# Image-text embedding, attention and capacity-limited top-two mixture-of-experts layer

A Trainium2 kernel in raw Bass, and a series of changes to it. Each change is traced through the code, then its result is given.

After an embedding phase, the kernel pipelines two image pairs and sixteen text pairs: in step `s` it projects pair `s`, attends pair `s - 1`, runs output projection and routing for pair `s - 2`, and assigns expert slots to pair `s - 3`. Each compute engine walks the slots `k` of a step in its own program order, and the engines meet through counting semaphores such as `ond`, `ate`, `cud` and `cpd`. In PSUM, `ops` holds the attention output and the text counts; `po` holds the output projection, the router products and the image counts, and `poh` is the fp16 view of `po`'s bank. TensorE writes these banks, and VectorE and ScalarE copy them out. GpSimd scatters the routed rows to `xg_d`, and a last phase runs the experts and adds their rows into `out`.

## The inputs

The reference program's inputs, by name, type and shape:

~~~text
x: float32 [32, 3, 64, 64]
txt: float32 [32, 128, 192]
L0_tok_ln_gamma: float32 [3840]
L0_tok_ln_beta: float32 [3840]
L0_tok_W: float32 [3840, 192]
L0_tok_b: float32 [192]
L0_attn_W_Q: float32 [12, 192, 64]
L0_attn_W_K: float32 [12, 192, 64]
L0_attn_W_V: float32 [12, 192, 64]
L0_attn_W_O: float32 [768, 192]
L0_ffn_Wr: float32 [192, 8]
L0_ffn_w1: float32 [8, 192, 768]
L0_ffn_b1: float32 [8, 768]
L0_ffn_w2: float32 [8, 768, 192]
L0_ffn_b2: float32 [8, 192]
~~~

## The kernel

This version passes the check below. Parts that the changes do not touch are left out, as marked.

~~~python
from contextlib import ExitStack
import concourse.bass as bass
from concourse import mybir
F32 = mybir.dt.float32
F16 = mybir.dt.float16
BF16 = mybir.dt.bfloat16
I32 = mybir.dt.int32
U32 = mybir.dt.uint32
ALU = mybir.AluOpType
ACT = mybir.ActivationFunctionType
X = mybir.AxisListType.X
P = 128
EPS = 1e-5
D = 192
NI, IT, TT = 32, 16, 128
SEQ = IT + TT
TOK = NI * SEQ
H, DH = 12, 64
HD = H * DH
NE, FF = 8, 768
CAP = int(TOK / NE * 1.5)
WC, EC, TC, ROW = D, D + 2, D + 3, D + 4
XP = 18
WS = 64.0
QS = 8.0
RS = 1024.0
NPAIR_A = 2
NPAIR = NPAIR_A + NI // 2
UNITS = 8
KB = [[(0, 0, 128)], [(128, 0, 64), (0, 64, 64)], [(64, 0, 128)]]
BLK = [P] * (CAP // P) + ([CAP % P] if CAP % P else [])
NB = len(BLK)
FB = CAP // P
HALF = CAP // 2
def head_of(pos):
    g, r = divmod(pos, 3)
    return 6 * (g // 2) + g % 2 + 2 * r
def build(nc, x, txt, gam, bet, wemb, bemb, wq, wk, wv, wo, wr, w1, b1, w2, b2, out):
    himg_d = nc.dram_tensor("himg_d", (NI * IT, D), F32, kind="Internal").ap()
    vimg_d = nc.dram_tensor("vimg_d", (NI * IT, 2, HD), F16, kind="Internal").ap()
    xg_d = nc.dram_tensor("xg_d", (NE * CAP, ROW), I32, kind="Internal").ap()
    with ExitStack() as ctx:
        def sb(name, shape, dt, c=ctx):
            return c.enter_context(nc.sbuf_tensor(name, shape, dt))
        def sem(name):
            return ctx.enter_context(nc.semaphore(name))
        def ps(name, shape, dt):
            return ctx.enter_context(nc.psum_tensor(name, shape, dt))
# ... lines 49 to 123 left out
        def load192(eng, dst, src, s):
            n = 0
            for b, parts in enumerate(KB):
                for r, p0, k in parts:
                    eng.dma_start(dst(b, p0, k), src(r, k)).then_inc(s, 16)
                    n += 1
            return n
        SPLITS = [(0, 0), (1, 1), (2, 0), (3, 1)]
        LDW = [16 * 6, 16 * 12, 16 * 6, 16 * (12 + 4)]
        def split_hi(a, n, what, place):
            a.wait_ge(ld_w[n], LDW[n])
            if what < 3:
                a.activation(wqkvh[:, what, 0:HD], stage[:, place, 0:HD], ACT.Copy, scale=QS)
                a.activation(wqkvh[:, what, HD:3 * HD], stage[:, place, HD:3 * HD], ACT.Copy, scale=WS).then_inc(sp_hi, 1)
            else:
                a.activation(wrh[:, :, :], wr32[:, :, :], ACT.Copy, scale=RS)
                a.activation(woh[:, :, :], stage[:, place, 0:6 * D].rearrange("p (c n) -> p c n", n=D),
                             ACT.Copy, scale=WS).then_inc(sp_hi, 1)
        def split_lo(v, n, what, place):
            v.wait_ge(ld_w[n], LDW[n])
            v.wait_ge(sp_hi, n + 1)
            if what < 2:
                v.scalar_tensor_tensor(wqkvl[:, what, 0:HD], stage[:, place, 0:HD], QS, wqkvh[:, what, 0:HD],
                                       ALU.mult, ALU.subtract)
                v.scalar_tensor_tensor(wqkvl[:, what, HD:3 * HD], stage[:, place, HD:3 * HD], WS,
                                       wqkvh[:, what, HD:3 * HD], ALU.mult, ALU.subtract).then_inc(sp_lo, 1)
            elif what == 3:
                v.scalar_tensor_tensor(wrl[:, :, :], wr32[:, 0:2, :], RS, wrh[:, 0:2, :], ALU.mult, ALU.subtract)
                v.scalar_tensor_tensor(wol[:, :, :], stage[:, place, 0:6 * D].rearrange("p (c n) -> p c n", n=D), WS,
                                       woh[:, :, :], ALU.mult, ALU.subtract).then_inc(sp_lo, 1)
        def evac_t(eng, w, odd):
            for q in range(odd, 8, 2):
                n = min(8, 60 - 8 * q)
                eng.wait_ge(e_tp, 8 * w + q + 1)
                if w and q == odd:
                    eng.wait_ge(e_ps, w)
                dst = tte[:, 8 * q:8 * q + n, :]
                src = ptp[odd][:, 0:n * P].rearrange("p (n q) -> p n q", n=n)
                if odd:
                    eng.tensor_copy(dst, src).then_inc(e_td, 1)
                else:
                    eng.activation(dst, src, ACT.Copy).then_inc(e_ta, 1)
        OFF = [(1, 1), (1, 0), (1, 2), (0, 1), (2, 1)]
        with nc.Block() as block:
# ... lines 168 to 211 left out
            def _(g):
                g.memset(ident[:, :], 0.0).then_inc(c_set, 1)
                g.memset(identb[:, :], 0.0).then_inc(c_set, 1)
                g.memset(maskt[:, :, :], 0.0).then_inc(c_set, 1)
                g.memset(maski[:, :, :], 0.0).then_inc(c_set, 1)
                g.memset(tri[:, :], 1.0).then_inc(c_set, 1)
                g.memset(ones[:, :], 1.0).then_inc(c_set, 1)
                g.memset(rowmask[:, :, :], 1.0).then_inc(c_set, 1)
                g.memset(seli[:, :], 1.0).then_inc(c_set, 1)
                g.memset(zrow[:, :, :], 0).then_inc(c_set, 1)
# ... lines 222 to 237 left out
                g.iota(iota8[:, :], pattern=[[1, NE]], base=0, channel_multiplier=0,
                       allow_small_or_imprecise_dtypes=True).then_inc(c_set, 1)
                g.iota(zid, pattern=[[P, NB], [1, 1]], base=TOK, channel_multiplier=1).then_inc(c_set, 1)
                g.wait_ge(c_set, 21)
# ... lines 242 to 262 left out
                for w in range(4):
                    g.wait_ge(e_nx, w + 1)
                    g.wait_ge(e_hi, w + 1)
                    if w >= 2:
                        g.wait_ge(e_tp, 8 * (w - 1))
                    g.tensor_tensor(nxl[:, w % 2], nx[:, :, :, :].rearrange("p s r c -> p s (r c)"), nxh[:, w % 2], ALU.subtract).then_inc(e_lo, 1)
                g.wait_ge(pref, 16 * (2 * NE + 2))
            @block.scalar
            def _(a):
                for n, (what, place) in enumerate(SPLITS[:2]):
                    split_hi(a, n, what, place)
                for h in range(2):
                    a.wait_ge(e_wg, 2 + h)
                    a.activation(weh[:, 15 * h:15 * h + 15, :], wg[:, 15 * h:15 * h + 15, :], ACT.Copy).then_inc(e_wh, 1)
                for w in range(4):
                    a.wait_ge(e_nx, w + 1)
                    if w >= 2:
                        a.wait_ge(e_tp, 8 * (w - 1))
                    a.activation(nxh[:, w % 2], nx[:, :, :, :].rearrange("p s r c -> p s (r c)"), ACT.Copy).then_inc(e_hi, 1)
                    if w >= 1:
                        evac_t(a, w - 1, 0)
# ... lines 284 to 287 left out
            def _(v):
# ... lines 289 to 308 left out
                for h in range(2):
                    v.wait_ge(e_wh, h + 1)
                    v.tensor_tensor(wel[:, 15 * h:15 * h + 15, :], wg[:, 15 * h:15 * h + 15, :],
                                    weh[:, 15 * h:15 * h + 15, :], ALU.subtract).then_inc(e_wl, 1)
                v.wait_ge(e_beta, 1)
                v.tensor_tensor(cb[:, :], po[:, 0:D], bb[:, :], ALU.add).then_inc(ec, 1)
                v.wait_ge(e_beta, 2)
                v.tensor_copy(b1t[:, :], pj[0][:, 0:NE * 6])
                v.wait_ge(e_rs, 1)
                def window(w):
                    if w:
                        v.wait_ge(e_lo, w)
                        v.wait_ge(e_hi, w)
                    rows = pad[:, :, :, 16 * w:16 * w + 16].rearrange("p c r w -> p (c r) w")
                    shifted = bass.AP(tensor=rows.tensor, offset=rows.offset, ap=[rows.ap[0], [1, 3], rows.ap[1], rows.ap[2]])
                    v.tensor_scalar(nx[:, :, :, :], shifted, emv[:, w, 0:1], ers[:, w:w + 1],
                                    ALU.subtract, ALU.mult).then_inc(e_nx, 1)
                window(0)
                window(1)
                for w in range(4):
# ... lines 329 to 334 left out
                    v.wait_ge(ec, 13)
                    v.scalar_tensor_tensor(him[:, w, :], ops[:, 0:D], 1.0 / WS, cb[:, :], ALU.mult, ALU.add).then_inc(e_him, 1)
            @block.tensor
            def _(pe):
# ... lines 339 to 412 left out
        sm = sb("sm", [P, 8], F32, att)
        pk = sb("pk", [P, 2, 2], F32, att)
        ix = sb("ix", [P, 2, 2], F32, att)
        oh = sb("oh", [P, 2, 2, NE], F32, att)
        ma = sb("ma", [P, 4, NE], F16, att)
        mb = sb("mb", [P, 4, NE], F16, att)
        c4 = sb("c4", [P, 4 * NE], F32, att)
        pos = sb("pos", [P, 2, NE], F32, att)
        ohp = sb("ohp", [P, 2, 2, NE], F32, att)
        pk2 = sb("pk2", [P, 2, 2], F32, att)
        sl = sb("sl", [P, 2, 2], F32, att)
        ov = sb("ov", [P, 2, 2], F32, att)
        sli = sb("sli", [P, 2, 2], I32, att)
# ... lines 426 to 447 left out
        S = {n: sem(n) for n in names}
        def isb(p):
            return not isinstance(p, int) or p >= NPAIR_A
        def wait(eng, name, v):
            if isinstance(v, int) and v <= 0:
                return
            eng.wait_ge(S[name], v)
            if eng is nc.sync and not isinstance(v, int):
                fixed(eng)
        def fixed(eng):
            eng.nop(nofuse=True)
        class Chain:
            def __init__(self, name):
                self.name, self.n = name, 0
            def done(self, ins):
                ins.then_inc(S[self.name], 1)
                self.n = self.n + 1
                return ins
            def here(self, eng):
                eng.wait_ge(S[self.name], self.n)
        SLOTS = 11
        LAG_T, LAG_V = 2, 3
        def unit(u):
            return u // 4, u % 4
        def step_pe(pe, s, par, pre, pro, attn, post, place):
# ... lines 473 to 493 left out
            def transpose_x(p):
                wait(pe, "x16r", p + 1)
                wait(pe, "pjl", 10 * pp + 9)
                for j in range(2):
                    for b in range(3):
                        mm = pe.transpose(pjh[0][:, (3 * j + b) * P:(3 * j + b + 1) * P],
                                          x16[:, apar, j, b * P:(b + 1) * P], ident[:, :])
                mm.then_inc(S["xtp"], 1)
            for k in range(SLOTS):
# ... lines 503 to 533 left out
                        pe.transpose(bank[:, r * P:(r + 1) * P], ph[:, u % 2, r, :], ident[:, :])
                        mm = pe.transpose(bank[:, (3 + r) * P:(4 + r) * P], pl[:, u % 2, r, :], ident[:, :])
                    if isb(pa):
                        mm = pe.transpose(bank[:, 6 * P:7 * P], pi[:, u % 2, :, :, :].rearrange("p r t c -> p (r t c)"),
                                          ident[:, :])
                    mm.then_inc(S["ptd"], 1)
                if place and k == (1 if isb(s - 3) else 0):
                    count_pe(pe, s - 3)
                if post:
                    post_pe(pe, k, pq, 1 - apar)
                if attn and LAG_V <= k:
                    u = k - LAG_V
                    j, g = unit(u)
                    wait(pe, "ptv" if u % 2 else "pta", 4 * pa + u // 2 + 1)
                    if u % 2 == 0:
                        wait(pe, "ond", 4 * pa + u // 2)
                    if u == 0 and place:
                        wait(pe, "cpd", s - 2)
                    if u == 0 and isb(pa):
                        wait(pe, "vil", 16 * 12 * (pa - 1))
                    z = u % 2 * 192
                    if isb(pa):
                        for w in range(2):
                            mm = pe.matmul(ops[:, z:z + 192], pt[:, u % 2, 6, :],
# ... lines 558 to 565 left out
                                       stop=st or r == 2)
                    mm.then_inc(S["pvd"], 1)
        TERMS = [(0, 0, 0), (0, 1, 1), (0, 2, 2), (1, 0, 0), (1, 1, 1)]
        def post_pe(pe, k, p, par):
            if k < 4:
                j, z = divmod(k, 2)
                if k == 0:
                    wait(pe, "dld", p)
                    if isinstance(p, int) and 0 < p < 3:
                        wait(pe, "cpd", p)
                else:
                    wait(pe, "ate", 4 * p + k)
                wait(pe, "asl", 4 * p + 2 * j + 2)
                for c in range(6):
                    mm = pe.transpose(poh[:, c * P:(c + 1) * P], a16[:, par, j, z, c * P:(c + 1) * P], ident[:, :])
                mm.then_inc(S["atp"], 1)
            if k == 4:
                wait(pe, "ate", 4 * p + 4)
                for j in range(2):
                    n = 0
                    for c in range(6):
                        for z, w in ((0, woh), (0, wol), (1, woh)):
                            mm = pe.matmul(po[:, j * D:(j + 1) * D], at[:, j, z, c, :], w[:, c, :], start=n == 0, stop=n == 17)
                            n += 1
                mm.then_inc(S["wod"], 1)
            if k == 8:
                wait(pe, "h1d", p + 1)
                wait(pe, "l2l", p + 1)
                for j in range(2):
                    for b in range(3):
                        mm = pe.transpose(poh[:, (3 * j + b) * P:(3 * j + b + 1) * P], x2_of(p)[:, j, b * P:(b + 1) * P], ident[:, :])
                mm.then_inc(S["x2p"], 1)
            if k == 9:
                wait(pe, "x2e", p + 1)
                for j in range(2):
                    for n, (w, b, e) in enumerate(TERMS):
                        mm = pe.matmul(po[:, j * NE:(j + 1) * NE], x2t[:, e, j * P:(j + 1) * P], (wrh, wrl)[w][:, b, :],
                                       start=n == 0, stop=n == 4)
                mm.then_inc(S["rtd"], 1)
        def count_pe(pe, p):
            wait(pe, "mhd", p + 1)
            if isb(p):
                wait(pe, "ond", 4 * (min(p + 2, NPAIR) if isinstance(p, int) else p + 2))
                cc = ops[:, 384:416]
                pe.matmul(cc, tri[:, :], ma[:, :, :].rearrange("p a e -> p (a e)"), start=True, stop=False)
                mm = pe.matmul(cc, ones[:, :], mb[:, :, :].rearrange("p a e -> p (a e)"), start=False, stop=True)
            elif p == 0:
                mm = pe.matmul(po[:, 0:NE], ident[:, :], mimg[:, 0, :], start=True, stop=True)
            else:
                im = mimg[:, :, :].rearrange("p t e -> p (t e)")
                pe.matmul(po[:, 0:32], tri[:, :], im, start=True, stop=True)
                for q in range(8):
                    mm = pe.matmul(po[:, 32 * (q + 1):32 * (q + 2)], rowmask[:, q, :], im, start=True, stop=True)
            mm.then_inc(S["cud"], 1)
        def step_dve(v, ch, s, par, pre, pro, attn, post, place):
            pp, pa, pq, pr = s, s - 1, s - 2, s - 3
            apar = 1 - par
            def norm(b):
                j, hb = divmod(b, 2)
                wait(v, "pvd", 8 * pa + 2 * b + 2)
                wait(v, "exd", 8 * pa + 2 * b + 2)
                wait(v, "asl", 4 * pa + b - 1)
                wait(v, "ond", 4 * pa + b)
                v.reciprocal(ri[:, :], rs[:, j, 2 * hb:2 * hb + 2, :].rearrange("p g r -> p (g r)")).then_inc(S["rid"], 1)
                wait(v, "rid", 4 * pa + b + 1)
                v.tensor_tensor(a32[:, b % 2, :, :], ops[:, 0:384].rearrange("p (h d) -> p h d", h=6),
                                ri[:, :].unsqueeze(2).broadcast_to((P, 6, DH)), ALU.mult).then_inc(S["ond"], 1)
            for k in range(SLOTS + 1):
                if attn and k < UNITS:
# ... lines 635 to 637 left out
                    v.tensor_reduce(nm[:, k % 2, :], sps[k % 2][:, 0:3 * SEQ].rearrange("p (r c) -> p r c", r=3)[:, :, lo:SEQ],
                                    X, ALU.max, negate=True).then_inc(S["mxd"], 1)
                if attn and 1 <= k <= UNITS:
                    u = k - 1
                    wait(v, "exd", 8 * pa + u + 1)
                    wait(v, "ptd", 8 * pa + u - 1)
                    v.tensor_copy(ph[:, u % 2, :, :], p32[:, u % 2, :, IT:SEQ]).then_inc(S["phd"], 1)
                    if isb(pa):
                        v.tensor_copy(pi[:, u % 2, 0:3, 0, :], p32[:, u % 2, :, 0:IT]).then_inc(S["phi"], 1)
                if attn and k >= 5 and k % 2 == 1:
                    norm((k - 5) // 2)
                if pro and k < 10:
                    n = k
                    wait(v, "pjh", 10 * pp + n + 1)
                    bank = pj[k % 2]
                    if k < 6:
                        v.scalar_tensor_tensor(qk[:, par, 1, n, :, :, IT:SEQ], bank[:, :].rearrange("p (t j c) -> p t j c", t=2, j=2),
                                               1.0 / WS, qk[:, par, 0, n, :, :, IT:SEQ], ALU.mult, ALU.subtract).then_inc(S["pjl"], 1)
                    else:
                        j, hf = divmod(k - 6, 2)
                        v.scalar_tensor_tensor(v16[:, par, j, 1, hf * 384:(hf + 1) * 384], bank[:, 0:384], 1.0 / WS,
                                               v16[:, par, j, 0, hf * 384:(hf + 1) * 384], ALU.mult, ALU.subtract).then_inc(S["pjl"], 1)
                if attn and LAG_T <= k < LAG_T + UNITS and k % 2 == 1:
                    u = k - LAG_T
# ... lines 662 to 670 left out
                    ch.here(v)
                    fixed(v)
                    for j in range(2):
                        v.bn_aggr(mv[:, j, :], bst[:, j, :]).then_inc(S["stat"], 1)
                if pre and k == 4:
                    scaled(v, hin[:, (par + 1) % 2], mv, rstd, xn, s + 1, "rst", "x16r", "xna")
                if place and k == (2 if isb(pr) else 0):
                    place_dve(v, ch, pr)
                if post and k < SLOTS:
                    post_dve(v, ch, k, pq)
        def evac_pt(f, pa, u):
            n = 7 if isb(pa) else 6
            return f(pt[:, u % 2, 0:n, :], ptp[u % 2][:, 0:n * P].rearrange("p (n c) -> p n c", n=n))
        def post_dve(v, ch, k, p):
            B = isb(p)
            if k < 4:
                j, z = divmod(k, 2)
                wait(v, "atp", 4 * p + k + 1)
                v.tensor_copy(at[:, j, z, :, :], poh[:, 0:6 * P].rearrange("p (c q) -> p c q", c=6)).then_inc(S["ate"], 1)
            if k == 5:
                wait(v, "wod", p + 1)
                wait(v, "hres_ld", 16 * (p + 1))
                wait(v, "outd", 32 * p)
                wait(v, "l2n", 2 * p)
                v.scalar_tensor_tensor(h1[:, :, :], po[:, 0:2 * D].rearrange("p (j n) -> p j n", j=2), 1.0 / WS, hres[:, p_par(p), :, :],
                                       ALU.mult, ALU.add).then_inc(S["h1d"], 1)
                wait(v, "h1d", p + 1)
                for j in range(2):
                    ch.done(v.bn_stats(bst2[:, j, :], h1[:, j, :]))
                ch.here(v)
                fixed(v)
                for j in range(2):
                    v.bn_aggr(mv2[:, j, :], bst2[:, j, :]).then_inc(S["st2"], 1)
            if k == 6:
                scaled(v, h1, mv2, rstd2, xn2, p, "l2r", "l2l", "l2n")
            if k == 9:
                wait(v, "rtd", p + 1)
                wait(v, "erd", p)
                ch.done(v.tensor_scalar(lg[:, :, :], po[:, 0:2 * NE].rearrange("p (j e) -> p j e", j=2), 1.0 / RS, None, ALU.mult))
                ch.here(v)
                fixed(v)
                for j in range(2):
# ... lines 713 to 715 left out
                for j in range(2):
                    ch.done(v.max_index(mi[:, j, :], mx[:, j, :], lg[:, j, :]))
                v.tensor_tensor(dl[:, :, :], mx[:, :, :], mx[:, :, 0:1].broadcast_to((P, 2, 8)), ALU.subtract).then_inc(S["dld"], 1)
                ch.here(v)
                t0 = 2 * p if not B else None
# ... lines 721 to 727 left out
                if B:
                    wait(v, "cud", p)
                    ch.done(v.tensor_tensor(ma[:, 0:2, :], oht[:, :, 0, :], oht[:, :, 1, :], ALU.add))
                    ch.here(v)
                    ch.done(v.tensor_copy(mb[:, 1:3, :], ma[:, 0:1, :].broadcast_to((P, 2, NE))))
                    v.tensor_tensor(mb[:, 3, :], ma[:, 0, :], ma[:, 1, :], ALU.add).then_inc(S["mhd"], 1)
                    ch.here(v)
                else:
                    v.tensor_tensor(mimg[:, t0:t0 + 2, :], oht[:, :, 0, :], oht[:, :, 1, :], ALU.add).then_inc(S["mhd"], 1)
            if k == 10:
                wait(v, "erd", p + 1)
                ch.done(v.tensor_reduce(sm[:, 0:2], exr[:, :, :], X, ALU.add))
                ch.here(v)
                ch.done(v.reciprocal(sm[:, 2:4], sm[:, 0:2]))
                ch.here(v)
                ch.done(v.tensor_tensor(pk[:, :, :], exr[:, :, 0:2], sm[:, 2:4].unsqueeze(2).broadcast_to((P, 2, 2)), ALU.mult))
# ... lines 744 to 751 left out
                ch.done(v.tensor_tensor(r_[:, :, WC:WC + 2].bitcast(F32), pk[:, :, :], sm[:, 6:8].unsqueeze(2).broadcast_to((P, 2, 2)), ALU.mult))
                ch.done(v.tensor_copy(r_[:, :, EC].bitcast(F32), (ix[:, :, 0] if B else iximg[:, 2 * p:2 * p + 2, 0])))
                if B:
                    ch.done(v.tensor_copy(r_[:, :, TC], tid[:, :]))
                    ch.here(v)
                    ch.done(v.tensor_scalar(tid[:, :], tid[:, :], float(2 * SEQ), None, ALU.add))
        def place_dve(v, ch, p):
            wait(v, "cud", p + 1)
            if isb(p):
                v.tensor_copy(c4[:, :], ops[:, 384:416]).then_inc(S["cpd"], 1)
                wait(v, "cpd", p + 1)
                b0 = 2 * (p - 2)
                cur = tb[:, bass.ds(b0 * NE, NE)].unsqueeze(1).broadcast_to((P, 2, NE))
                cc = c4[:, :].rearrange("p (a e) -> p a e", a=4)
                ch.done(v.tensor_tensor(pos[:, :, :], cc[:, 0:2, :], cur, ALU.add))
                ch.done(v.tensor_tensor(tb[:, bass.ds((b0 + 1) * NE, 2 * NE)].rearrange("p (a e) -> p a e", a=2), cc[:, 2:4, :], cur, ALU.add))
                ch.here(v)
                ch.done(v.tensor_tensor(pos[:, :, :], pos[:, :, :],
                                        ipre[:, bass.ds(b0 * NE, 2 * NE)].rearrange("p (a e) -> p a e", a=2), ALU.add))
                ch.here(v)
                slots(v, ch, ohp[:, :, :, :], oh[:, :, :, :], pos[:, :, :], pk2[:, :, :], sl[:, :, :], ov[:, :, :],
                      ix[:, :, :], sli[:, :, :], 2, "sld", p)
            elif p == 0:
                v.tensor_copy(cimg[:, 0, :], po[:, 0:NE]).then_inc(S["cpd"], 1)
            else:
                wait(v, "cpd", 1)
                ch.done(v.tensor_copy(ipre[:, :].rearrange("p (t j e) -> p t j e", t=4, j=8),
                                      po[:, 32:288].rearrange("p (j t e) -> p t j e", j=8, t=4)))
                ch.here(v)
                v.tensor_copy(cimg[:, :, :], po[:, 0:32].rearrange("p (t e) -> p t e", t=4)).then_inc(S["cpd"], 1)
                wait(v, "cpd", 2)
                ip = ipre[:, :].rearrange("p (t j e) -> p t j e", t=4, j=8)
                for t in range(1, 4):
                    tot = ipre[:, (8 * t - 1) * NE:8 * t * NE]
                    ch.here(v)
                    ch.done(v.tensor_tensor(cimg[:, t, :], cimg[:, t, :], tot, ALU.add))
                    i = v.tensor_tensor(ip[:, t], ip[:, t], tot.unsqueeze(1).broadcast_to((P, 8, NE)), ALU.add)
                    if t < 3:
                        ch.done(i)
                    else:
                        i.then_inc(S["sld"], 2)
        def slots(v, ch, ohp_, oh_, pos_, pk_, sl_, ov_, ix_, sli_, n, name, p, also=lambda: None):
            ch.done(v.tensor_tensor(ohp_, oh_, pos_.unsqueeze(2).broadcast_to((P, n, 2, NE)), ALU.mult))
            ch.here(v)
            ch.done(v.tensor_reduce(pk_, ohp_, X, ALU.add))
            ch.here(v)
            ch.done(v.scalar_tensor_tensor(sl_, ix_, float(CAP), pk_, ALU.mult, ALU.add))
            ch.done(v.tensor_scalar(ov_, pk_, float(CAP), 65536.0, ALU.is_ge, ALU.mult))
            also()
            ch.here(v)
            if p is not None:
                wait(v, "dsp", 64 * (p - 2))
            v.tensor_tensor(sli_, sl_, ov_, ALU.add).then_inc(S[name], 1)
        def p_par(p):
            return PAR[0]
        PAR = [0]
        def step_act(a, s, par, pre, pro, attn, post, place):
            pp, pa, pq = s, s - 1, s - 2
            for k in range(SLOTS + 1):
# ... lines 811 to 821 left out
                if pre and k == 10:
                    wait(a, "xtp", s + 2)
                    a.activation(xt[:, 1 - par, :, :].rearrange("p b (j c) -> p j b c", j=2),
                                 pjh[0][:, 0:6 * P].rearrange("p (j b c) -> p j b c", j=2, b=3), ACT.Copy).then_inc(S["xte"], 1)
                if pro and k < 10:
                    n = k
# ... lines 828 to 836 left out
                    if k < 6:
                        a.activation(qk[:, par, 0, n, :, :, IT:SEQ], bank[:, :].rearrange("p (t j c) -> p t j c", t=2, j=2),
                                     ACT.Copy, scale=1.0 / WS).then_inc(S["pjh"], 1)
                    else:
                        j, hf = divmod(k - 6, 2)
                        a.activation(v16[:, par, j, 0, hf * 384:(hf + 1) * 384], bank[:, 0:384], ACT.Copy,
                                     scale=1.0 / WS).then_inc(S["pjh"], 1)
                if attn and LAG_T <= k < LAG_T + UNITS and k % 2 == 0:
                    u = k - LAG_T
                    wait(a, "ptd", 8 * pa + u + 1)
                    wait(a, "pvd", 8 * pa + u - 1)
                    evac_pt(lambda o, i: a.activation(o, i, ACT.Copy), pa, u).then_inc(S["pta"], 1)
                if attn and k >= 5 and k % 2 == 1:
                    b = (k - 5) // 2
                    j, hb = divmod(b, 2)
                    wait(a, "ond", 4 * pa + b + 1)
                    if b == 0:
                        wait(a, "atp", 4 * (pa - 1))
                    a.activation(a16[:, 1 - par, j, 0, hb * 384:(hb + 1) * 384].rearrange("p (h d) -> p h d", h=6),
                                 a32[:, b % 2, :, :], ACT.Copy).then_inc(S["ash"], 1)
                if pre and k == 5:
                    wait(a, "xna", 2 * (s + 1) + 2)
                    wait(a, "xtp", s)
                    a.activation(x16[:, 1 - par, :, 0:D], xn[:, :, :], ACT.Copy).then_inc(S["xnh"], 1)
                if post:
                    p = pq
                    if k == 6:
                        wait(a, "l2n", 2 * p + 2)
                        if isb(p):
                            wait(a, "dsp", 64 * (p - 3))
                        a.activation(x2_of(p)[:, :, 0:D], xn2[:, :, :], ACT.Copy).then_inc(S["l2h"], 1)
                    if k == 8:
                        wait(a, "x2p", p + 1)
                        a.activation(x2t[:, :, :].rearrange("p b (j c) -> p j b c", j=2),
                                     poh[:, 0:6 * P].rearrange("p (j b c) -> p j b c", j=2, b=3), ACT.Copy).then_inc(S["x2e"], 1)
                    if k == 9:
                        wait(a, "dld", p + 1)
                        a.activation(exr[:, :, :], dl[:, :, :], ACT.Exp).then_inc(S["erd"], 1)
        def inv_std(g, c, rstd_, mv_, var, name, p):
            wait(g, var, 2 * p + 2)
            fixed(g)
            c.done(g.tensor_scalar(rstd_, mv_[:, :, 1], EPS, None, ALU.add))
            c.here(g)
            g.tensor_tensor(rstd_, rstd_, halfc[:, 0:2], ALU.pow).then_inc(S[name], 1)
        def scaled(v, h_, mv_, rstd_, xn_, p, inv, split, name):
            wait(v, inv, p + 1)
            wait(v, split, p)
            fixed(v)
            for j in range(2):
                v.tensor_scalar(xn_[:, j, :], h_[:, j, :], mv_[:, j, 0:1], rstd_[:, j:j + 1], ALU.subtract, ALU.mult).then_inc(S[name], 1)
        def x2_of(p):
            return (rows[:, PAR[0], :, 0:D] if isb(p) else rimg[:, 2 * p:2 * p + 2, 0:D]).bitcast(F16)
        def step_pool(g, c, s, par, pre, pro, attn, post, place):
            pp, pa, pq, pr = s, s - 1, s - 2, s - 3
            apar = 1 - par
            def split_a(b):
                j, hb = divmod(b, 2)
                wait(g, "ash", 4 * pa + b + 1)
                dst = [a16[:, apar, j, z, hb * 384:(hb + 1) * 384].rearrange("p (h d) -> p h d", h=6) for z in range(2)]
                g.tensor_tensor(dst[1], a32[:, b % 2, :, :], dst[0], ALU.subtract).then_inc(S["asl"], 1)
            for k in range(SLOTS + 1):
                if pro and isb(pp) and k == 0:
# ... lines 899 to 904 left out
                if attn and 1 <= k <= UNITS:
                    u = k - 1
                    wait(g, "phd", 8 * pa + u + 1)
                    if isb(pa):
                        wait(g, "phi", 8 * (pa - 2) + u + 1)
                        g.tensor_tensor(pi[:, u % 2, 0:3, 1, :], p32[:, u % 2, :, 0:IT], pi[:, u % 2, 0:3, 0, :], ALU.subtract).then_inc(S["pli"], 1)
                        wait(g, "pli", 8 * (pa - 2) + u + 1)
                    g.tensor_tensor(pl[:, u % 2, :, :], p32[:, u % 2, :, IT:SEQ], ph[:, u % 2, :, :], ALU.subtract).then_inc(S["pll"], 1)
                if place and isb(pr) and 3 <= k <= 6:
                    j, kk = divmod(k - 3, 2)
                    if k == 3:
                        wait(g, "sld", pr + 1)
                    fixed(g)
                    g.indirect_dma_start(xg_d, bass.IndirectOffsetOnAxis(ap=sli[:, j, kk:kk + 1], axis=0),
                                         rows[:, apar, j, :], None, bounds_check=NE * CAP - 1, oob_is_err=False).then_inc(S["dsp"], 16)
                if attn and k >= 5 and k % 2 == 1:
                    split_a((k - 5) // 2)
                if pre and k == 3:
                    inv_std(g, c, rstd[:, :], mv, "stat", "rst", s + 1)
                if post and k == 5:
                    inv_std(g, c, rstd2[:, :], mv2, "st2", "l2r", pq)
                if post and k == 6:
                    wait(g, "l2h", pq + 1)
                    x_ = x2_of(pq)
                    g.tensor_tensor(x_[:, :, D:2 * D], xn2[:, :, :], x_[:, :, 0:D], ALU.subtract).then_inc(S["l2l"], 1)
                if pre and k == 7:
                    x_ = x16[:, (par + 1) % 2]
                    wait(g, "xnh", s + 2)
                    g.tensor_tensor(x_[:, :, D:2 * D], xn[:, :, :], x_[:, :, 0:D], ALU.subtract).then_inc(S["x16r"], 1)
                if pro and not isb(pp) and k == 8:
                    wait(g, "pjl", 10 * pp + 6)
                    g.tensor_copy(kimg[:, :, :, 256 * pp:256 * (pp + 1)].rearrange("p z m (j c) -> p z m j c", j=2),
                                  qk[:, par, :, :, 1, :, IT:SEQ]).then_inc(S["kcp"], 1)
        def h_of(p):
            if isb(p):
                return txt[bass.ds(2 * (p - 2), 2)].rearrange("t p n -> p t n")
            return himg_d[256 * p:256 * (p + 1)].rearrange("(t p) n -> p t n", t=2)
        out_i = out[0:TOK, :].rearrange("(b s) n -> b s n", s=SEQ)
        def step_sp(sp, s, par, pre, pro, attn, post, place):
            pp, pa, pq = s, s - 1, s - 2
            if pre:
# ... lines 946 to 980 left out
        def stages(s):
            return dict(pre=0 <= s + 1 < NPAIR, pro=0 <= s < NPAIR, attn=0 <= s - 1 < NPAIR, post=0 <= s - 2 < NPAIR,
                        place=0 <= s - 3 < NPAIR)
# ... lines 984 to 1014 left out
        def finish_pool(g, c):
            g.wait_ge(S["init"], 2)
            for t in range(4):
                for kk in range(2):
                    g.indirect_dma_start(xg_d, bass.IndirectOffsetOnAxis(ap=slia[:, t, kk:kk + 1], axis=0), rimg[:, t, :], None,
                                         bounds_check=NE * CAP - 1, oob_is_err=False).then_inc(S["dsp"], 16)
            g.wait_ge(S["dsp"], 64 * (NPAIR - NPAIR_A + 2))
        with nc.Block() as block:
            @block.sync
            def _(sp):
                sp.wait_ge(S["init"], 1)
                run(sp, lambda s, par, st: step_sp(sp, s, par, **st))
                sp.wait_ge(S["outd"], 32 * NPAIR)
            @block.gpsimd
            def _(g):
# ... lines 1030 to 1042 left out
            def _(a):
                run(a, lambda s, par, st: step_act(a, s, par, **st))
            @block.vector
            def _(v):
                ch = Chain("chain")
                v.wait_ge(S["init"], 1)
                run(v, lambda s, par, st: step_dve(v, ch, s, par, **st), ch)
                finish_dve(v, ch)
            @block.tensor
            def _(pe):
                run(pe, lambda s, par, st: step_pe(pe, s, par, **st))
# ... lines 1054 to 1072 left out
        NX = (NB + 1) // 2
        NQ = 12
        F2AT = {0: 0, 2: 1, 4: 2, 6: 3, 8: 4, 9: 5, 11: 6}
        PREP0 = 7
        def m_sp(sp, t, par, prep, one, two):
            if prep:
# ... lines 1079 to 1084 left out
                for b, parts in enumerate(KB):
                    for r, p0, k in parts:
                        sp.dma_start(stage[p0:p0 + k, place, b * FF:(b + 1) * FF], w1[e, r:r + k, :].rearrange("o r n -> (o r) n")).then_inc(S["w1d"], 16)
                wait(sp, "xld", 32 * n)
                wait(sp, "gtp", NX * (n - 1))
                wait(sp, "sel", 2 * (n - 1))
                sp.dma_start(xg[:, place, 0:FB, :], xg_d[bass.ds(n * CAP, FB * P), :].rearrange("(b p) n -> p b n", p=P)).then_inc(S["xld"], 16)
                sp.dma_start(xg[0:CAP - FB * P, place, FB, :], xg_d[bass.ds(n * CAP + FB * P, CAP - FB * P), :]).then_inc(S["xld"], 16)
                wait(sp, "w2d", 16 * n)
                wait(sp, "w2ld", n - 1)
# ... lines 1095 to 1097 left out
                wait(sp, "y1d", NB * (n - 1))
                sp.dma_start(b2s[:, place, :], b2[e].broadcast_to((P, D))).then_inc(S["b2d"], 16)
        def m_pe(pe, t, par, prep, one, two):
            def rows_t(q):
                if q == 0:
                    wait(pe, "xld", 32 * (t + 2))
                wait(pe, "gte", NX * (t + 1) + q - 1)
                for b in range(2 * q, min(2 * q + 2, NB)):
                    for c in range(3):
                        o = xtb[q % 2][:, ((b % 2) * 3 + c) * P:((b % 2) * 3 + c) * P + BLK[b]]
                        mm = pe.transpose(o, xg[0:BLK[b], 1 - par, b, c * DH:(c + 1) * DH].bitcast(F16), ident[0:BLK[b], 0:BLK[b]])
                mm.then_inc(S["gtp"], 1)
# ... lines 1110 to 1137 left out
        def m_act(a, t, par, prep, one, two):
            def w1_hi():
                wait(a, "w1d", 16 * 4 * (t + 2))
                wait(a, "f1d", NQ * t)
                a.activation(w1h[:, 1 - par, :, :], stage[:, 1 - par, 0:3 * FF].rearrange("p (b n) -> p b n", b=3), ACT.Copy,
                             scale=WS).then_inc(S["w1hd"], 1)
            for q in range(NQ):
                if one:
# ... lines 1146 to 1153 left out
                    wait(a, "gld", NQ * t + q + 1)
                    a.activation(h16[:, par, 0, m, hf * HALF:(hf + 1) * HALF], g32[:, q % 2, :], ACT.Copy).then_inc(S["hhd"], 1)
                if one and q == 1:
                    wait(a, "w2d", 16 * (t + 1))
# ... lines 1158 to 1162 left out
                if two and q in F2AT:
# ... lines 1164 to 1166 left out
                    if u == 0:
                        wait(a, "sel", 2 * (tt + 1))
                        wait(a, "add", 16 * NB * tt)
                    a.activation(y2[0:n, u, :], y1[0:n, u % 2, :], ACT.Copy, scale=wsel[0:n, 1 - par, 2, u:u + 1]).then_inc(S["y2d"], 1)
            if prep and not one:
                w1_hi()
        def m_dve(v, ch, t, par, prep, one, two):
            def w1_lo():
                wait(v, "w1hd", t + 2)
                v.scalar_tensor_tensor(w1l[:, 1 - par, :, :], stage[:, 1 - par, 0:2 * FF].rearrange("p (b n) -> p b n", b=2), WS,
                                       w1h[:, 1 - par, 0:2, :], ALU.mult, ALU.subtract).then_inc(S["w1ld"], 1)
            def rows_e(q):
                wait(v, "gtp", NX * (t + 1) + q + 1)
                for b in range(2 * q, min(2 * q + 2, NB)):
                    i = v.tensor_copy(xgt[:, 1 - par, :, b * P:b * P + BLK[b]],
                                      xtb[q % 2][:, (b % 2) * 3 * P:((b % 2) * 3 + 3) * P].rearrange("p (c n) -> p c n", c=3)[:, :, 0:BLK[b]])
                i.then_inc(S["gte"], 1)
            def choose():
                wait(v, "xld", 32 * (t + 1))
                wait(v, "add", 16 * NB * (t - 1))
                x_ = xg[:, par]
                wt = [x_[:, :, WC + z].bitcast(F32) for z in range(2)]
                fixed(v)
                for z, op in ((0, ALU.is_equal), (1, ALU.not_equal)):
                    ch.done(v.scalar_tensor_tensor(wsel[:, par, z, :], x_[:, :, EC].bitcast(F32), iota8[:, bass.ds(t, 1)],
                                                   wt[z], op, ALU.mult))
                v.tensor_copy(tok[:, par, :, 0], x_[:, :, TC]).then_inc(S["sel"], 1)
                ch.here(v)
                v.tensor_tensor(wsel[:, par, 2, :], wsel[:, par, 0, :], wsel[:, par, 1, :], ALU.add).then_inc(S["sel"], 1)
# ... lines 1196 to 1224 left out
        def m_pool(g, t, par, prep, one, two):
            if two:
                tt = t - 1
                for u, n in enumerate(BLK):
                    wait(g, "y2d", NB * tt + u + 1)
                    if u == 0:
                        wait(g, "sel", 2 * (tt + 1))
                        wait(g, "add", 16 * NB * tt)
                    fixed(g)
                    g.indirect_dma_start(out, bass.IndirectOffsetOnAxis(ap=tok[0:n, 1 - par, u, :], axis=0),
                                         y2[0:n, u, :], None, compute_op=ALU.add).then_inc(S["add"], 16)
# ... lines 1236 to 1251 left out
            def _(sp):
                steps(sp, lambda *a: m_sp(sp, *a))
                sp.wait_ge(S["add"], 16 * NB * NE)
            @block.gpsimd
            def _(g):
                steps(g, lambda *a: m_pool(g, *a))
            @block.scalar
            def _(a):
                steps(a, lambda *b: m_act(a, *b))
            @block.vector
            def _(v):
                v.memset(xg[:, :, FB, :], 0).then_inc(S["xgz"], 1)
                ch = Chain("mchain")
                steps(v, lambda *a: m_dve(v, ch, *a), ch)
            @block.tensor
            def _(pe):
                steps(pe, lambda *a: m_pe(pe, *a))
INS = ["x", "txt", "L0_tok_ln_gamma", "L0_tok_ln_beta", "L0_tok_W", "L0_tok_b", "L0_attn_W_Q", "L0_attn_W_K", "L0_attn_W_V",
       "L0_attn_W_O", "L0_ffn_Wr", "L0_ffn_w1", "L0_ffn_b1", "L0_ffn_w2", "L0_ffn_b2"]
def kernel(**inputs):
# ... lines 1272 to 1276 left out
    for name in INS:
        a = np.ascontiguousarray(inputs[name])
        arrays[f"in_{name}"] = a
        args.append(nc.dram_tensor(f"in_{name}", a.shape, mybir.dt.from_np(a.dtype), kind="ExternalInput").ap())
    out = nc.dram_tensor("out", (TOK + CAP, D), F32, kind="ExternalOutput").ap()
# ... lines 1282 to 1285 left out
~~~

## The check

Each version is built for the chip and then run in the instruction-level simulator with its race detector on. The run must end, and the outputs must be finite and agree with the reference within bounds. A version can fail by a data race (a PSUM bank conflict among them), a semaphore race, a deadlock, NaN or inf, wrong values, a read of memory that it has not written, or a refusal by the build. The simulator fills memory that was never written with NaN and refuses most reads of bytes that still belong to an earlier tile.

## Change 1, to the kernel above

~~~diff
--- before.py
+++ after.py
@@ -605,7 +605,7 @@
         def count_pe(pe, p):
             wait(pe, "mhd", p + 1)
             if isb(p):
-                wait(pe, "ond", 4 * (min(p + 2, NPAIR) if isinstance(p, int) else p + 2))
+                wait(pe, "ond", 4 * (p + 2))
                 cc = ops[:, 384:416]
                 pe.matmul(cc, tri[:, :], ma[:, :, :].rearrange("p a e -> p (a e)"), start=True, stop=False)
                 mm = pe.matmul(cc, ones[:, :], mb[:, :, :].rearrange("p a e -> p (a e)"), start=False, stop=True)
@@ -646,6 +646,8 @@
                         v.tensor_copy(pi[:, u % 2, 0:3, 0, :], p32[:, u % 2, :, 0:IT]).then_inc(S["phi"], 1)
                 if attn and k >= 5 and k % 2 == 1:
                     norm((k - 5) // 2)
+                if place and k == 0:
+                    place_dve(v, ch, pr)
                 if pro and k < 10:
                     n = k
                     wait(v, "pjh", 10 * pp + n + 1)
@@ -674,8 +676,6 @@
                         v.bn_aggr(mv[:, j, :], bst[:, j, :]).then_inc(S["stat"], 1)
                 if pre and k == 4:
                     scaled(v, hin[:, (par + 1) % 2], mv, rstd, xn, s + 1, "rst", "x16r", "xna")
-                if place and k == (2 if isb(pr) else 0):
-                    place_dve(v, ch, pr)
                 if post and k < SLOTS:
                     post_dve(v, ch, k, pq)
         def evac_pt(f, pa, u):
@@ -683,11 +683,7 @@
             return f(pt[:, u % 2, 0:n, :], ptp[u % 2][:, 0:n * P].rearrange("p (n c) -> p n c", n=n))
         def post_dve(v, ch, k, p):
             B = isb(p)
-            if k < 4:
-                j, z = divmod(k, 2)
-                wait(v, "atp", 4 * p + k + 1)
-                v.tensor_copy(at[:, j, z, :, :], poh[:, 0:6 * P].rearrange("p (c q) -> p c q", c=6)).then_inc(S["ate"], 1)
-            if k == 5:
+            if k == 4:
                 wait(v, "wod", p + 1)
                 wait(v, "hres_ld", 16 * (p + 1))
                 wait(v, "outd", 32 * p)
@@ -701,9 +697,9 @@
                 fixed(v)
                 for j in range(2):
                     v.bn_aggr(mv2[:, j, :], bst2[:, j, :]).then_inc(S["st2"], 1)
-            if k == 6:
+            if k == 5:
                 scaled(v, h1, mv2, rstd2, xn2, p, "l2r", "l2l", "l2n")
-            if k == 9:
+            if k == 8:
                 wait(v, "rtd", p + 1)
                 wait(v, "erd", p)
                 ch.done(v.tensor_scalar(lg[:, :, :], po[:, 0:2 * NE].rearrange("p (j e) -> p j e", j=2), 1.0 / RS, None, ALU.mult))
@@ -734,7 +730,7 @@
                     ch.here(v)
                 else:
                     v.tensor_tensor(mimg[:, t0:t0 + 2, :], oht[:, :, 0, :], oht[:, :, 1, :], ALU.add).then_inc(S["mhd"], 1)
-            if k == 10:
+            if k == 9:
                 wait(v, "erd", p + 1)
                 ch.done(v.tensor_reduce(sm[:, 0:2], exr[:, :, :], X, ALU.add))
                 ch.here(v)
@@ -755,11 +751,22 @@
                     ch.done(v.tensor_copy(r_[:, :, TC], tid[:, :]))
                     ch.here(v)
                     ch.done(v.tensor_scalar(tid[:, :], tid[:, :], float(2 * SEQ), None, ALU.add))
+            if k == 10:
+                wait(v, "cud", p + 1)
+                if B:
+                    wait(v, "sld", p)
+                    v.tensor_copy(c4[:, :], po[:, 0:32]).then_inc(S["cpd"], 1)
+                elif p == 0:
+                    v.tensor_copy(cimg[:, 0, :], po[:, 0:NE]).then_inc(S["cpd"], 1)
+                else:
+                    wait(v, "cpd", 1)
+                    ch.done(v.tensor_copy(ipre[:, :].rearrange("p (t j e) -> p t j e", t=4, j=8),
+                                          po[:, 32:288].rearrange("p (j t e) -> p t j e", j=8, t=4)))
+                    ch.here(v)
+                    v.tensor_copy(cimg[:, :, :], po[:, 0:32].rearrange("p (t e) -> p t e", t=4)).then_inc(S["cpd"], 1)
         def place_dve(v, ch, p):
-            wait(v, "cud", p + 1)
+            wait(v, "cpd", p + 1)
             if isb(p):
-                v.tensor_copy(c4[:, :], ops[:, 384:416]).then_inc(S["cpd"], 1)
-                wait(v, "cpd", p + 1)
                 b0 = 2 * (p - 2)
                 cur = tb[:, bass.ds(b0 * NE, NE)].unsqueeze(1).broadcast_to((P, 2, NE))
                 cc = c4[:, :].rearrange("p (a e) -> p a e", a=4)
@@ -771,15 +778,7 @@
                 ch.here(v)
                 slots(v, ch, ohp[:, :, :, :], oh[:, :, :, :], pos[:, :, :], pk2[:, :, :], sl[:, :, :], ov[:, :, :],
                       ix[:, :, :], sli[:, :, :], 2, "sld", p)
-            elif p == 0:
-                v.tensor_copy(cimg[:, 0, :], po[:, 0:NE]).then_inc(S["cpd"], 1)
-            else:
-                wait(v, "cpd", 1)
-                ch.done(v.tensor_copy(ipre[:, :].rearrange("p (t j e) -> p t j e", t=4, j=8),
-                                      po[:, 32:288].rearrange("p (j t e) -> p t j e", j=8, t=4)))
-                ch.here(v)
-                v.tensor_copy(cimg[:, :, :], po[:, 0:32].rearrange("p (t e) -> p t e", t=4)).then_inc(S["cpd"], 1)
-                wait(v, "cpd", 2)
+            elif p == 1:
                 ip = ipre[:, :].rearrange("p (t j e) -> p t j e", t=4, j=8)
                 for t in range(1, 4):
                     tot = ipre[:, (8 * t - 1) * NE:8 * t * NE]
@@ -860,16 +859,20 @@
                     a.activation(x16[:, 1 - par, :, 0:D], xn[:, :, :], ACT.Copy).then_inc(S["xnh"], 1)
                 if post:
                     p = pq
-                    if k == 6:
+                    if k == 5:
                         wait(a, "l2n", 2 * p + 2)
                         if isb(p):
                             wait(a, "dsp", 64 * (p - 3))
                         a.activation(x2_of(p)[:, :, 0:D], xn2[:, :, :], ACT.Copy).then_inc(S["l2h"], 1)
-                    if k == 8:
+                    if k < 4:
+                        j, z = divmod(k, 2)
+                        wait(a, "atp", 4 * p + k + 1)
+                        a.activation(at[:, j, z, :, :], poh[:, 0:6 * P].rearrange("p (c q) -> p c q", c=6), ACT.Copy).then_inc(S["ate"], 1)
+                    if k == 7:
                         wait(a, "x2p", p + 1)
                         a.activation(x2t[:, :, :].rearrange("p b (j c) -> p j b c", j=2),
                                      poh[:, 0:6 * P].rearrange("p (j b c) -> p j b c", j=2, b=3), ACT.Copy).then_inc(S["x2e"], 1)
-                    if k == 9:
+                    if k == 8:
                         wait(a, "dld", p + 1)
                         a.activation(exr[:, :, :], dl[:, :, :], ACT.Exp).then_inc(S["erd"], 1)
         def inv_std(g, c, rstd_, mv_, var, name, p):
~~~

The change moves the `at` evacuation from VectorE to ScalarE, runs later post stages one slot earlier, and copies the counts out of PSUM in `post_dve`. Two things are to be checked: whether `po[:, 0:32]` holds the text pairs' counts when `c4` is filled from it, and whether every `ond` increment `count_pe` awaits is issued without VectorE first passing its `cud` wait at `k == 10`.

For a text pair `count_pe` writes `cc = ops[:, 384:416]`, while the new `k == 10` branch fills `c4` from `po[:, 0:32]`. `c4` would therefore receive numbers that are not the counts. That wrong-value fault stands behind the `cud` wait of the same branch.

Take `p = 2`, the first text pair. VectorE runs its post stage in step 4, where `pa` is 3. Pairs 0 to 2 have given `ond` 12 increments, and `norm` at slots 5, 7 and 9 brings it to 15. At `k == 10` VectorE waits for `cud` >= 3, and pairs 0 and 1, whose counts need no `ond`, have raised 2.

The third increment belongs to `count_pe(pe, 2)` in step 5, which first waits for `ond` >= 4 * (2 + 2) = 16. The sixteenth is `norm(3)` at slot 11, behind the `cud` wait in VectorE's strict FIFO queue. TensorE and VectorE wait for each other: a deadlock. Pair 17 would later ask for 76 of only 72 `ond` increments, but that step is never reached.

Verdict: it deadlocks.

Result: the version deadlocked.

~~~text
DeadlockException: Deadlock detected!
simulate(): machine quiescent with 11 timeline(s) still parked — deadlock:
  Core 0: DVE waits for PE, PE waits for DVE.
  The program has branches, so an instruction said to be still to come may never run.
  Core 0: DVE is stuck at I-4389 (EventSemaphore, just before kernel.py:758): cud (Sem172) is 2 and must be >= 3. PE I-7790 (Matmult, kernel.py:611) would add 1, but comes 1 instruction after I-7789, where PE is stuck; 7 more instructions would add to it.
  Core 0: PE is stuck at I-7789 (Matmult, kernel.py:610): ond (Sem153) is 15 and must be >= 16. DVE I-4397 (TensorTensor, kernel.py:631) would add 1, but comes 5 instructions after I-4389, where DVE is stuck; 24 more instructions would add to it.
[cut]
~~~

## Change 2, to the kernel above

~~~diff
--- before.py
+++ after.py
@@ -547,8 +547,6 @@
                     wait(pe, "ptv" if u % 2 else "pta", 4 * pa + u // 2 + 1)
                     if u % 2 == 0:
                         wait(pe, "ond", 4 * pa + u // 2)
-                    if u == 0 and place:
-                        wait(pe, "cpd", s - 2)
                     if u == 0 and isb(pa):
                         wait(pe, "vil", 16 * 12 * (pa - 1))
                     z = u % 2 * 192
~~~

The change removes TensorE's wait on `cpd` before the first attention-value matmul of a step writes `ops`. Two things are to be checked: whether the remaining waits order the copy of `ops[:, 384:416]` into `c4` before that matmul, and whether those waits are present in every step where `attn` and `place` both run.

For a text pair, `count_pe` writes `ops[:, 384:416]` in slot 1 and `place_dve` copies it to `c4` in slot 2. The first attention-value matmul, `u = 0`, comes in slot 3, after `post_pe` of that slot. There `post_pe` waits for `ate` >= 4 * p + 3. Each `post_dve` call with `k < 4` adds one, so that value is the copy of slot 2.

In VectorE's slot 2, `place_dve` precedes `post_dve`, and `wait(v, "cpd", p + 1)` directly after the `c4` copy holds the queue until the copy has finished. So `ate` at 4 * p + 3 proves that `ops` has been read, and the matmul, later in TensorE's program order, is ordered behind it.

`attn` with `place` means 3 <= `s` <= 18. `post` covers 2 <= `s` <= 19, so the `ate` wait is present in each of those steps. In steps 3 and 4 the placed pairs are image pairs: `place_dve` reads `po`, not `ops`, and `post_pe` still waits for `cpd` 1 and 2 before writing `poh`. Both places hold.

Verdict: it passes the check.

Result: the version passed the check.

## Change 3, to the kernel above

~~~diff
--- before.py
+++ after.py
@@ -674,7 +674,7 @@
                         v.bn_aggr(mv[:, j, :], bst[:, j, :]).then_inc(S["stat"], 1)
                 if pre and k == 4:
                     scaled(v, hin[:, (par + 1) % 2], mv, rstd, xn, s + 1, "rst", "x16r", "xna")
-                if place and k == (2 if isb(pr) else 0):
+                if place and k == 2:
                     place_dve(v, ch, pr)
                 if post and k < SLOTS:
                     post_dve(v, ch, k, pq)
~~~

The change calls `place_dve` at slot 2 for image pairs as well as text pairs, instead of slot 0 for image pairs. Two things are to be checked: whether `po` still holds the image counts when `place_dve` reads it, and whether the `cpd` value awaited by `post_pe` at `k == 0` can be reached without VectorE first passing an `atp` wait in `post_dve`.

In step 3 TensorE runs `count_pe(pe, 0)` in slot 0, which writes `po[:, 0:NE]` and raises `cud`. The next call in that slot, `post_pe` with `p = 1`, waits for `cpd` >= 1 because `0 < p < 3`, and only then transposes into `poh`, the view of that bank. The counts stay intact until they are copied, whichever slot holds the copy, so the first place is closed.

`cpd` gets its first increment from `v.tensor_copy(cimg[:, 0, :], po[:, 0:NE])` in `place_dve`, which now runs in VectorE's slot 2. Slots 0 and 1 come first. In slot 0, `post_dve` with `p = 1` waits for `atp` >= 4 * 1 + 0 + 1 = 5.

Pair 0 gave `atp` four increments. The fifth sits on the transposes of `post_pe` at `k == 0`, behind TensorE's `cpd` wait. TensorE needs `cpd` from VectorE's slot 2, and VectorE cannot leave slot 0 without `atp` from TensorE. The circle is closed and the kernel deadlocks.

Verdict: it deadlocks.

Result: the version deadlocked.

~~~text
DeadlockException: Deadlock detected!
simulate(): machine quiescent with 6 timeline(s) still parked — deadlock:
  Core 0: DVE waits for PE, PE waits for DVE.
  The program has branches, so an instruction said to be still to come may never run.
  Core 0: DVE is stuck at I-3949 (TensorCopy, kernel.py:689): atp (Sem156) is 4 and must be >= 5. PE I-6854 (Matmult, kernel.py:580) would add 1, but comes 6 instructions after I-6848, where PE is stuck; 35 more instructions would add to it.
  Core 0: PE is stuck at I-6848 (EventSemaphore, just before kernel.py:580): cpd (Sem173) is 0 and must be >= 1. DVE I-3979 (TensorCopy, kernel.py:775) would add 1, but comes 20 instructions after I-3949, where DVE is stuck; 9 more instructions would add to it.
[cut]
~~~

## Change 4, on top of change 2

~~~diff
--- before.py
+++ after.py
@@ -416,7 +416,6 @@
         oh = sb("oh", [P, 2, 2, NE], F32, att)
         ma = sb("ma", [P, 4, NE], F16, att)
         mb = sb("mb", [P, 4, NE], F16, att)
-        c4 = sb("c4", [P, 4 * NE], F32, att)
         pos = sb("pos", [P, 2, NE], F32, att)
         ohp = sb("ohp", [P, 2, 2, NE], F32, att)
         pk2 = sb("pk2", [P, 2, 2], F32, att)
@@ -603,7 +602,7 @@
         def count_pe(pe, p):
             wait(pe, "mhd", p + 1)
             if isb(p):
-                wait(pe, "ond", 4 * (min(p + 2, NPAIR) if isinstance(p, int) else p + 2))
+                wait(pe, "sld", p)
                 cc = ops[:, 384:416]
                 pe.matmul(cc, tri[:, :], ma[:, :, :].rearrange("p a e -> p (a e)"), start=True, stop=False)
                 mm = pe.matmul(cc, ones[:, :], mb[:, :, :].rearrange("p a e -> p (a e)"), start=False, stop=True)
@@ -756,11 +755,9 @@
         def place_dve(v, ch, p):
             wait(v, "cud", p + 1)
             if isb(p):
-                v.tensor_copy(c4[:, :], ops[:, 384:416]).then_inc(S["cpd"], 1)
-                wait(v, "cpd", p + 1)
                 b0 = 2 * (p - 2)
                 cur = tb[:, bass.ds(b0 * NE, NE)].unsqueeze(1).broadcast_to((P, 2, NE))
-                cc = c4[:, :].rearrange("p (a e) -> p a e", a=4)
+                cc = ops[:, 384:416].rearrange("p (a e) -> p a e", a=4)
                 ch.done(v.tensor_tensor(pos[:, :, :], cc[:, 0:2, :], cur, ALU.add))
                 ch.done(v.tensor_tensor(tb[:, bass.ds((b0 + 1) * NE, 2 * NE)].rearrange("p (a e) -> p a e", a=2), cc[:, 2:4, :], cur, ALU.add))
                 ch.here(v)
@@ -776,8 +773,8 @@
                 ch.done(v.tensor_copy(ipre[:, :].rearrange("p (t j e) -> p t j e", t=4, j=8),
                                       po[:, 32:288].rearrange("p (j t e) -> p t j e", j=8, t=4)))
                 ch.here(v)
-                v.tensor_copy(cimg[:, :, :], po[:, 0:32].rearrange("p (t e) -> p t e", t=4)).then_inc(S["cpd"], 1)
-                wait(v, "cpd", 2)
+                ch.done(v.tensor_copy(cimg[:, :, :], po[:, 0:32].rearrange("p (t e) -> p t e", t=4)))
+                v.sem_inc(S["cpd"], 1)
                 ip = ipre[:, :].rearrange("p (t j e) -> p t j e", t=4, j=8)
                 for t in range(1, 4):
                     tot = ipre[:, (8 * t - 1) * NE:8 * t * NE]
~~~

The change drops `c4`, reads text counts directly from `ops`, makes `count_pe` wait on `sld` instead of `ond`, and raises the second image `cpd` with a separate `sem_inc`. Two things are to be checked: whether `norm` has finished reading `ops` before `count_pe` writes that bank, and whether `cpd` reaches 2 only after the `cimg` copy has finished reading `po`.

`count_pe` for `p = 2` runs in step 5 and now waits for `mhd` >= 3 and `sld` >= 2. VectorE raises these in step 4, in slots 9 and 0. `norm(3)` of pair 3 reads `ops[:, 0:384]` in slot 11 of step 4, so neither wait covers that read. No printed wait replaces `ond` there, but step 4 meets a fault first.

In step 4 `place_dve` handles pair 1. The copy of `po[:, 0:32]` into `cimg` now raises `chain`, and `v.sem_inc(S["cpd"], 1)` follows with no wait between them. The PSUM page classes semaphore operations as sequencer-only: the sequencer waits for earlier instructions to be dispatched, not completed. `cpd` therefore reaches 2 while the copy can still be reading `po`.

TensorE's `post_pe` with `p = 2` waits for `dld` >= 2, `cpd` >= 2 and `asl` >= 10, the first and last of which come from step 3. It then transposes into `poh`, the same bank. VectorE's read and TensorE's write are unordered on one bank and the same partitions: a data race and a PSUM collision.

Verdict: it fails with a data race.

Result: the version failed with a data race.

~~~text
PsumBankConflict: PSUM bank conflict (core 0): PE WRITE(po) and the earlier DVE READ(po) both use PSUM bank 7, partitions 0-31, and nothing orders them: the earlier instruction is DVE instruction #324 and engine PE is only synchronized with DVE instructions through #323. Two engines may not access one 2048-byte PSUM bank within the same 32-partition quadrant at the same time, reads included and whether or not their bytes overlap (here partitions 0-127 on DVE and 0-127 on PE): the bank is one single-ported RAM per partition and the hardware does not arbitrate. On trn2 the NEFF runs to completion and NRT reports TRAINIUM_NC_ERROR_TYPE_PSUM_COLLISION (NRT_EXEC_COMPLETED_WITH_ERR, code 1004), a colliding read can return corrupted data and a colliding Activation or DVE write is mostly dropped; measured for every pairing of a PE write, an Activation read or write and a DVE read or write in one block, clean across quadrants and across banks. Order the two with a semaphore wait, or put them on different banks. (neuron-cc's scheduler fences such pairs, in a pass concourse does not run; Tile serializes the accesses to each PSUM bank.)
[cut]
~~~

## Change 5, to the kernel above

~~~diff
--- before.py
+++ after.py
@@ -910,9 +910,9 @@
                         g.tensor_tensor(pi[:, u % 2, 0:3, 1, :], p32[:, u % 2, :, 0:IT], pi[:, u % 2, 0:3, 0, :], ALU.subtract).then_inc(S["pli"], 1)
                         wait(g, "pli", 8 * (pa - 2) + u + 1)
                     g.tensor_tensor(pl[:, u % 2, :, :], p32[:, u % 2, :, IT:SEQ], ph[:, u % 2, :, :], ALU.subtract).then_inc(S["pll"], 1)
-                if place and isb(pr) and 3 <= k <= 6:
-                    j, kk = divmod(k - 3, 2)
-                    if k == 3:
+                if place and isb(pr) and 1 <= k <= 4:
+                    j, kk = divmod(k - 1, 2)
+                    if k == 1:
                         wait(g, "sld", pr + 1)
                     fixed(g)
                     g.indirect_dma_start(xg_d, bass.IndirectOffsetOnAxis(ap=sli[:, j, kk:kk + 1], axis=0),
@@ -921,16 +921,16 @@
                     split_a((k - 5) // 2)
                 if pre and k == 3:
                     inv_std(g, c, rstd[:, :], mv, "stat", "rst", s + 1)
+                if pre and k == 6:
+                    x_ = x16[:, (par + 1) % 2]
+                    wait(g, "xnh", s + 2)
+                    g.tensor_tensor(x_[:, :, D:2 * D], xn[:, :, :], x_[:, :, 0:D], ALU.subtract).then_inc(S["x16r"], 1)
                 if post and k == 5:
                     inv_std(g, c, rstd2[:, :], mv2, "st2", "l2r", pq)
                 if post and k == 6:
                     wait(g, "l2h", pq + 1)
                     x_ = x2_of(pq)
                     g.tensor_tensor(x_[:, :, D:2 * D], xn2[:, :, :], x_[:, :, 0:D], ALU.subtract).then_inc(S["l2l"], 1)
-                if pre and k == 7:
-                    x_ = x16[:, (par + 1) % 2]
-                    wait(g, "xnh", s + 2)
-                    g.tensor_tensor(x_[:, :, D:2 * D], xn[:, :, :], x_[:, :, 0:D], ALU.subtract).then_inc(S["x16r"], 1)
                 if pro and not isb(pp) and k == 8:
                     wait(g, "pjl", 10 * pp + 6)
                     g.tensor_copy(kimg[:, :, :, 256 * pp:256 * (pp + 1)].rearrange("p z m (j c) -> p z m j c", j=2),
~~~

The change issues GpSimd's scatters to `xg_d` two slots earlier and moves the `x16r` subtraction from slot 7 to slot 6, ahead of the post stages. Two things are to be checked: whether `sld` can reach `pr + 1` without any GpSimd work queued behind that wait, and whether `xnh` can reach `s + 2` without any GpSimd work queued behind the moved subtraction.

`sld` reaches `pr + 1` in VectorE's slot 2. `place_dve` there needs `cud`, whose `count_pe` waits on `mhd` and `ond` values raised in earlier steps, and `dsp` 64 * (pr - 2), from earlier text pairs' scatters. VectorE's slots 0 and 1 need `atp`, whose transposes wait on `asl` from the previous step. In slot 1 GpSimd issues unit 0's `pl` subtraction before the scatter. Unit 1's is queued behind the wait, but VectorE first needs unit 1's `ptd` in slot 3. The wait is reachable.

`xnh` reaches `s + 2` in ScalarE's slot 5. That copy needs `xna` from `scaled` in VectorE's slot 4, which needs `rst` from GpSimd's slot 3, and `xtp` >= `s` from earlier steps. The `a16` copy ahead of it needs `ond` from `norm(0)`, hence `pvd` for units 0 and 1, whose `pl` subtractions are in GpSimd slots 1 and 2.

Newly behind the moved subtraction stand `l2l`, whose `l2h` ScalarE issues in slot 6, and unit 6's subtractions and `split_a(1)` in slot 7. The `xnh` chain uses none of them, so both places hold.

Verdict: it passes the check.

Result: the version passed the check.
